# A change to a kernel

A Trainium2 kernel in Tile for eight cores. Each change is traced through the code before it is run; then its result is given, and at the end why.

## The reference

~~~python
import numpy as np
import jax
import jax.numpy as jnp
def _softmax(x, axis=-1):
    return jax.nn.softmax(x, axis=axis)
def _gelu(x):
    return jax.nn.gelu(x, approximate=True)
def _silu(x):
    return jax.nn.silu(x)
def _sigmoid(x):
    return jax.nn.sigmoid(x)
def _layernorm(x, axis=-1, eps=1e-05):
    m = jnp.mean(x, axis=axis, keepdims=True)
    v = jnp.var(x, axis=axis, keepdims=True)
    return (x - m) / jnp.sqrt(v + eps)
def _scatter_add(tgt, idx, src, axis=0):
    return tgt.at[idx].add(src)
def _segment_sum(src, seg, n):
    return jax.ops.segment_sum(src, seg, n)
kernel_name = 'mk_seq_postln_d1_jaxref_r4_2c2746'
def setup_float32(seed: int=0):
    np.random.seed(seed)
    _w = jnp.asarray
    def _L0_attn_setup():
        import jax, jax.numpy as jnp
        import numpy as np
        D_MODEL = 256
        NUM_HEADS = 16
        HEAD_DIM = D_MODEL // NUM_HEADS
        key = jax.random.key(0)
        ks = jax.random.split(key, 5)
        B, S = (4, 512)
        x = jax.random.normal(ks[0], (B, S, D_MODEL), dtype=jnp.float32)
        scale = 1.0 / np.sqrt(D_MODEL)
        qkv_w = jax.random.normal(ks[1], (3 * D_MODEL, D_MODEL), dtype=jnp.float32) * scale
        qkv_b = jnp.zeros((3 * D_MODEL,), dtype=jnp.float32)
        out_w = jax.random.normal(ks[2], (D_MODEL, D_MODEL), dtype=jnp.float32) * scale
        out_b = jnp.zeros((D_MODEL,), dtype=jnp.float32)
        return {'x': x, 'qkv_w': qkv_w, 'qkv_b': qkv_b, 'out_w': out_w, 'out_b': out_b}
    _L0_attn_in = _L0_attn_setup()
    def _L0_ffn_setup():
        import jax, jax.numpy as jnp
        import numpy as np
        B, S, H = (2, 1024, 256)
        E, K, I = (8, 2, 352)
        key = jax.random.key(0)
        ks = jax.random.split(key, 9)
        sc = 0.02
        return {'hidden_states': jax.random.normal(ks[0], (B, S, H), jnp.float32), 'gate_w': jax.random.normal(ks[1], (E, H), jnp.float32) * sc, 'w_gate': jax.random.normal(ks[2], (E, H, I), jnp.float32) * sc, 'w_up': jax.random.normal(ks[3], (E, H, I), jnp.float32) * sc, 'w_down': jax.random.normal(ks[4], (E, I, H), jnp.float32) * sc, 'sw_gate': jax.random.normal(ks[5], (H, I), jnp.float32) * sc, 'sw_up': jax.random.normal(ks[6], (H, I), jnp.float32) * sc, 'sw_down': jax.random.normal(ks[7], (I, H), jnp.float32) * sc, 'shared_gate_w': jax.random.normal(ks[8], (1, H), jnp.float32) * sc}
    _L0_ffn_in = _L0_ffn_setup()
    _d = {'L0_attn_x': _L0_attn_in['x'], 'L0_attn_qkv_w': _L0_attn_in['qkv_w'], 'L0_attn_qkv_b': _L0_attn_in['qkv_b'], 'L0_attn_out_w': _L0_attn_in['out_w'], 'L0_attn_out_b': _L0_attn_in['out_b'], 'L0_ffn_gate_w': _L0_ffn_in['gate_w'], 'L0_ffn_w_gate': _L0_ffn_in['w_gate'], 'L0_ffn_w_up': _L0_ffn_in['w_up'], 'L0_ffn_w_down': _L0_ffn_in['w_down'], 'L0_ffn_sw_gate': _L0_ffn_in['sw_gate'], 'L0_ffn_sw_up': _L0_ffn_in['sw_up'], 'L0_ffn_sw_down': _L0_ffn_in['sw_down'], 'L0_ffn_shared_gate_w': _L0_ffn_in['shared_gate_w']}
    _x0 = _d['L0_attn_x']
    _d['L0_attn_x'] = jax.random.normal(jax.random.fold_in(jax.random.key(0), 1), (8, 1024, 256), dtype=_x0.dtype)
    del _x0
    return _d
def reference_float32(L0_attn_x, L0_attn_qkv_w, L0_attn_qkv_b, L0_attn_out_w, L0_attn_out_b, L0_ffn_gate_w, L0_ffn_w_gate, L0_ffn_w_up, L0_ffn_w_down, L0_ffn_sw_gate, L0_ffn_sw_up, L0_ffn_sw_down, L0_ffn_shared_gate_w):
    def _L0_attn_ref(x, qkv_w, qkv_b, out_w, out_b):
        import jax, jax.numpy as jnp
        import numpy as np
        D_MODEL = 256
        NUM_HEADS = 16
        HEAD_DIM = D_MODEL // NUM_HEADS
        B, S, _ = x.shape
        qkv = x @ qkv_w.T + qkv_b
        q, k, v = jnp.split(qkv, 3, axis=-1)
        q = q.reshape(B, S, NUM_HEADS, HEAD_DIM).transpose(0, 2, 1, 3)
        k = k.reshape(B, S, NUM_HEADS, HEAD_DIM).transpose(0, 2, 1, 3)
        v = v.reshape(B, S, NUM_HEADS, HEAD_DIM).transpose(0, 2, 1, 3)
        scores = jnp.einsum('bhqd,bhkd->bhqk', q, k) / np.sqrt(HEAD_DIM).astype(np.float32)
        attn = jax.nn.softmax(scores, axis=-1)
        context = jnp.einsum('bhqk,bhkd->bhqd', attn, v)
        context = context.transpose(0, 2, 1, 3).reshape(B, S, D_MODEL)
        return context @ out_w.T + out_b
    def _L0_ffn_ref(hidden_states, gate_w, w_gate, w_up, w_down, sw_gate, sw_up, sw_down, shared_gate_w):
        import jax, jax.numpy as jnp
        import numpy as np
        B, S, H = (2, 1024, 256)
        E, K, I = (8, 2, 352)
        b, s, h = hidden_states.shape
        x = hidden_states.reshape(-1, h)
        logits = jnp.einsum('th,eh->te', x, gate_w)
        probs = jax.nn.softmax(logits.astype(jnp.float32), axis=-1)
        topk_w, topk_i = jax.lax.top_k(probs, K)
        topk_w = topk_w / jnp.sum(topk_w, axis=-1, keepdims=True)
        combine = jnp.sum(jax.nn.one_hot(topk_i, E, dtype=topk_w.dtype) * topk_w[..., None], axis=1)
        combine = combine.astype(x.dtype)
        g = jnp.einsum('th,ehi->eti', x, w_gate)
        u = jnp.einsum('th,ehi->eti', x, w_up)
        eo = jnp.einsum('eti,eih->eth', jax.nn.silu(g) * u, w_down)
        out = jnp.einsum('te,eth->th', combine, eo)
        sg = jax.nn.sigmoid(jnp.einsum('th,oh->to', x, shared_gate_w))
        so = jax.nn.silu(x @ sw_gate) * (x @ sw_up) @ sw_down
        out = out + sg * so
        return out.reshape(b, s, h)
    x = L0_attn_x
    x = _layernorm(x + _L0_attn_ref(x, L0_attn_qkv_w, L0_attn_qkv_b, L0_attn_out_w, L0_attn_out_b), axis=-1)
    x = _layernorm(x + _L0_ffn_ref(x, L0_ffn_gate_w, L0_ffn_w_gate, L0_ffn_w_up, L0_ffn_w_down, L0_ffn_sw_gate, L0_ffn_sw_up, L0_ffn_sw_down, L0_ffn_shared_gate_w), axis=-1)
    return x
_drawn_inputs = setup_float32
def setup_float32(seed=0):
    import zlib
    import numpy as np
    out = dict(_drawn_inputs(seed))
    spreads = {'L0_attn_qkv_b': (0.0, 0.1), 'L0_attn_out_b': (0.0, 0.1)}
    factors = {'L0_ffn_gate_w': 4.616,
     'L0_ffn_w_gate': 4.053,
     'L0_ffn_w_up': 4.014,
     'L0_ffn_w_down': 4.003,
     'L0_ffn_sw_gate': 5.509,
     'L0_ffn_sw_up': 5.466,
     'L0_ffn_sw_down': 5.456,
     'L0_ffn_shared_gate_w': 8.0}
    for name, (base, spread) in spreads.items():
        noise = np.random.default_rng([zlib.crc32(name.encode()), seed]).standard_normal(out[name].shape)
        drawn = base * np.exp(spread * noise) if base else spread * noise
        out[name] = jnp.asarray(drawn.astype(out[name].dtype))
    for name, factor in factors.items():
        out[name] = (out[name] * factor).astype(out[name].dtype)
    return out
def setup_inputs():
    return {k: jnp.asarray(v).astype(jnp.bfloat16) for k, v in setup_float32(0).items()}
def reference(**inputs):
    out = reference_float32(**{k: v.astype(jnp.float32) for k, v in inputs.items()})
    return jax.tree.map(lambda v: v.astype(jnp.bfloat16), out)
~~~

## The kernel

This version passes the check below. Parts that the changes do not touch are left out, as marked.

~~~python
import concourse.bass as bass
import concourse.tile as tile
from concourse import mybir
F32 = mybir.dt.float32
BF16 = mybir.dt.bfloat16
AF = mybir.ActivationFunctionType
ALU = mybir.AluOpType
AX = mybir.AxisListType
S = 1024
D = 256
H = 16
E = 8
I = 352
BLOCKS = [128, 256, 256, 256, 128]
GAMMA = 0.2
NCH = 25
PE, ACT, DVE, POOL, SP = "pe", "act", "dve", "pool", "sp"
def input_shard_spec():
    return {"L0_attn_x": (("core_a", "core_b", "hbm"), None, None)}
class Buf:
    def __init__(self, cls, shape=None, dtype=None):
        self.cls, self.shape, self.dtype = cls, shape, dtype
        self.writers, self.readers, self.left, self.slot, self.tile = [], [], 0, None, None
    def __getitem__(self, k):
        return self.tile[k]
class Op:
    def __init__(self, eng, dur, fn, prio, lat):
        self.eng, self.dur, self.fn, self.prio, self.lat = eng, dur, fn, prio, lat
        self.deps, self.new, self.uses, self.start, self.end, self.idx = [], [], [], None, None, 0
class Graph:
    def __init__(self, classes):
        self.ops = []
        self.classes = classes
        self.last = {}
        self.scores = 0
        self.table = 0
    def op(self, eng, dur, fn, r=(), w=(), prio=0.0, lat=0.0, after=(), chain=None):
        o = Op(eng, dur, fn, prio, lat)
        o.alts = list(zip(eng, dur, fn)) if isinstance(eng, list) else [(eng, dur, fn)]
        o.idx = len(self.ops)
        for b in r:
            o.deps += b.writers
            b.readers.append(o)
        for b in w:
            if not b.writers and b.cls is not None:
                o.new.append(b)
            o.deps += b.writers
            b.writers.append(o)
        for b in {id(b): b for b in list(r) + list(w)}.values():
            if b.cls is not None:
                o.uses.append(b)
                b.left += 1
        o.deps += list(after)
        if chain is not None:
            if chain in self.last:
                o.deps.append(self.last[chain])
            self.last[chain] = o
        self.ops.append(o)
        return o
    def places(self, b):
        if not isinstance(b.cls, tuple):
            return (b.cls,)
        if b.cls[0] == "late":
            return b.cls[1:] if self.scores == 0 else b.cls[2:]
        return b.cls
    def schedule(self):
        free_at = {c: [0.0] * n for c, n in self.classes.items()}
        t_eng = {e: 0.0 for e in (PE, ACT, DVE, POOL, SP)}
        ndep = {}
        succ = {}
        for o in self.ops:
            o.deps = list({id(d): d for d in o.deps}.values())
            ndep[o] = len(o.deps)
            for d in o.deps:
                succ.setdefault(d, []).append(o)
        ready = {e: [] for e in t_eng}
        rt = {}
        def make_ready(o):
            for e, dur, fn in o.alts:
                t = 0.0
                for d in o.deps:
                    if d.eng == e:
                        l = 0.0 if e in (PE, SP) else 0.13
                    else:
                        l = 0.25
                    t = max(t, d.end + d.lat + l)
                rt[o, e] = t
                ready[e].append((o, dur, fn))
        for o in self.ops:
            if ndep[o] == 0:
                make_ready(o)
        order = []
        INF = 1e18
        n = len(self.ops)
        while len(order) < n:
            best = None
            for e, lst in ready.items():
                cands = []
                for o, dur, fn in lst:
                    t = max(t_eng[e], rt[o, e])
                    for b in o.new:
                        t = max(t, min(min(free_at[c]) for c in self.places(b)))
                    if t < INF and not any(
                        t2 + d2 < t + dur - 0.02
                        for e2, d2, _ in o.alts if e2 != e
                        for t2 in (max(t, t_eng[e2], rt[o, e2]),)
                    ):
                        cands.append((t, o, dur, fn))
                if not cands:
                    continue
                t0 = min(c[0] for c in cands)
                c = min((c for c in cands if c[0] <= t0 + 0.04), key=lambda c: (c[1].prio, c[1].idx))
                if best is None or c[0] < best[0]:
                    best = c + (e,)
            assert best is not None, "no op can be placed"
            t, o, o.dur, o.fn, o.eng = best
            if getattr(o, "table", False):
                self.table -= 1
            if getattr(o, "score", False):
                self.scores -= 1
            if hasattr(o, "placed"):
                o.placed()
            for e, _, _ in o.alts:
                ready[e] = [c for c in ready[e] if c[0] is not o]
            for b in o.new:
                cl = self.places(b)
                opts = [(max(free_at[c][k], t), ci, free_at[c][k], c, k) for ci, c in enumerate(cl) for k in range(len(free_at[c]))]
                _, _, _, c, k = min(opts)
                b.slot = (c, k)
                free_at[c][k] = 1e30
            o.start, o.end = t, t + o.dur
            t_eng[o.eng] = o.end
            for b in o.uses:
                b.left -= 1
                b.free = max(getattr(b, "free", 0.0), o.end + o.lat + 0.25)
                if b.left == 0:
                    free_at[b.slot[0]][b.slot[1]] = b.free
            order.append(o)
            for s in succ.get(o, ()):
                ndep[s] -= 1
                if ndep[s] == 0:
                    make_ready(s)
        self.length = max(o.end for o in order)
        return order
def kernel(tc, ins, outs):
    nc = tc.nc
    x_d = ins["L0_attn_x"]
    out_d = outs[0]
    pools = []
    def pool(**kw):
        p = tc.tile_pool(**kw)
        pools.append(p)
        return p.__enter__()
    const = pool(name="const", bufs=1)
    work = pool(name="work", bufs=1)
    psum = pool(name="psum", bufs=1, space=bass.MemoryType.PSUM)
    dram = pool(name="dram", bufs=1, space=bass.MemoryType.DRAM)
    classes = {
        "sc": 2, "pv": 1, "m": 3,
        "pt": 5, "cn": 2, "sq": 3, "tokf": 5, "tokh": 6, "tr": 5, "small": 16,
        "hs": 2, "cB": 2, "th": 4, "a": 4, "every": 1, "kT": 2, "cwT": 1, "cwd": 2, "chk": 2,
    }
    PS = {"sc", "pv", "m"}
    g_ = Graph(classes)
    cur = [g_]
    def op(*a, **k):
        return cur[0].op(*a, **k)
    man = tc.manual_schedule(
        engines={mybir.EngineType.PE, mybir.EngineType.Activation, mybir.EngineType.DVE, mybir.EngineType.Pool, mybir.EngineType.SP}
    )
    def c_act(n):
        return 0.093 + n * 0.833e-3
    def c_dve(n):
        return (n + 64) / 960.0
    def c_pe(n):
        return n * 0.48e-3
    def c_pool(n):
        return 0.06 + n * 2.16e-3
    x_sb = work.tile([128, 8, D], BF16, name="x_sb", tag="hs0", bufs=1)
    xb = const.tile([128, 8, D], F32, name="xb")
    qkvw = work.tile([128, 6, D], BF16, name="qkvw", tag="hs1", bufs=1)
    wo_sb = const.tile([128, 2, D], BF16, name="wo_sb")
    gw_sb = const.tile([16, D], BF16, name="gw_sb")
    bqk = [const.tile([4, 4, 32], BF16, name=f"bqk{i}") for i in range(2)]
    bcol = const.tile([128, 8], F32, name="bcol")
    vb_bc = const.tile([128, D], BF16, name="vb_bc")
    ob_bc = const.tile([128, D], BF16, name="ob_bc")
    ident = const.tile([128, 128], BF16, name="ident")
    sel = const.tile([128, 128], BF16, name="sel")
    neghalf = const.tile([128, 4], F32, name="neghalf")
    front = work.tile([128, 4096], BF16, name="front", tag="every0", bufs=1)
    wT = [front[:, i * 1024 : (i + 1) * 1024].rearrange("p (k h d) -> p k h d", k=2, h=H) for i in range(2)]
    xT = front[:, 2048:4096].rearrange("p (k s) -> p k s", k=2)
    wvT = const.tile([128, 2, D], BF16, name="wvT")
    woT = const.tile([128, 2, D], BF16, name="woT")
    gwT = const.tile([128, 2, 16], BF16, name="gwT")
    v_aug = const.tile([128, 8, H, 18], BF16, name="v_aug")
    qT = [const.tile([128, S], BF16, name=f"qT{g}") for g in range(4)]
    kz = [const.tile([128, S], BF16, name=f"kz{h}") for h in range(H)]
    recs = const.tile([128, 8, H, 1], F32, name="recs")
    wg = const.tile([128, 2, 9 * I], BF16, name="wg")
    wu = const.tile([128, 2, 9 * I], BF16, name="wu")
    wd = const.tile([128, NCH, D], BF16, name="wd")
    P = lambda: Buf(None)
    nc.sync.dma_start(out=x_sb[:, 0:4, :], in_=x_d[0, 0:512, :].rearrange("(n p) d -> p n d", p=128))
    nc.scalar.dma_start(
        out=qkvw[:, 0:4, :], in_=ins["L0_attn_qkv_w"][0:512, :].rearrange("(n p) d -> p n d", p=128)
    )
    nc.sync.dma_start(out=x_sb[:, 4:8, :], in_=x_d[0, 512:1024, :].rearrange("(n p) d -> p n d", p=128))
    for i in range(2):
        nc.vector.memset(bqk[i][:], 0.0)
    nc.vector.memset(bqk[1][:, :, 16:17], 1.0)
    qkvb_d = ins["L0_attn_qkv_b"]
    for i in range(2):
        nc.sync.dma_start(
# ... lines 216 to 236 left out
    for j in range(4):
        nc.gpsimd.memset(sel[32 * j : 32 * j + 16, 32 * j + 16 : 32 * j + 17], -4.0 * GAMMA)
    nc.gpsimd.memset(neghalf[:], -0.5)
    nc.gpsimd.memset(v_aug[:, :, :, 16:17], 1.0)
# ... lines 241 to 243 left out
    HEADPS = ("sc", "m")
    d_x = [op(SP, 0.0, lambda: None, lat=3.3 + 0.8 * k) for k in range(2)]
    d_w = op(SP, 0.0, lambda: None, lat=4.6)
    d_b = op(SP, 0.0, lambda: None, lat=5.5)
    d_late = op(SP, 0.0, lambda: None, lat=8.0)
    b_xT = [[P() for _ in range(2)] for _ in range(2)]
    def cp(n, f, src16=True):
        return (
            [DVE, ACT], [(n * (0.5 if src16 else 1.0) + 64) / 960.0, c_act(n)],
            [lambda: f(nc.vector.tensor_copy), lambda: f(nc.scalar.copy)],
        )
    def x_tr(kc, hf):
        t = Buf(HEADPS, [128, 512], BF16)
        def f():
            for n in range(4):
                nc.tensor.transpose(
                    t[:, n * 128 : (n + 1) * 128], x_sb[:, 4 * hf + n, kc * 128 : (kc + 1) * 128], ident[:]
                )
        op(PE, 0.43, f, w=[t], after=[d_x[hf]])
        cs = slice(hf * 512, hf * 512 + 512)
        op(*cp(512, lambda cpy: cpy(xT[:, kc, cs], t[:, :])), r=[t], w=[b_xT[kc][hf]])
    b_wT = [P(), P(), P(), P()]
    def w_tr(src, dst, b, dep, prio=0.0):
        t = Buf(HEADPS if prio == 0 else "m", [128, 2, D], BF16)
        def f():
            for kc in range(2):
                for n in range(2):
                    nc.tensor.transpose(
                        t[:, kc, n * 128 : (n + 1) * 128], src(n)[:, kc * 128 : (kc + 1) * 128], ident[:]
                    )
        op(PE, 0.43, f, w=[t], after=[dep], prio=prio)
        def e(cpy):
            cpy(
                dst, t[:, :, :].rearrange("p k (h d) -> p k h d", d=16) if len(dst.shape) == 4 else t[:, :, :]
            )
# ... lines 279 to 285 left out
    def f_b():
        for i in range(2):
            nc.tensor.transpose(
                tb[:, 4 * i : 4 * i + 4], bqk[i][:, :, :].rearrange("r j d -> r (j d)"), ident[0:4, 0:4]
            )
# ... lines 291 to 296 left out
    def proj_mm(p, i, g, hf):
        for kc in range(2):
            nc.tensor.matmul(
                p[:, :], wT[i][:, kc, 4 * g : 4 * g + 4, :].rearrange("p h d -> p (h d)"),
                xT[:, kc, hf * 512 : hf * 512 + 512], start=(kc == 0), stop=(kc == 1) and i == 1, skip_group_check=True,
            )
    kT_of = {}
    def k_proj(g, hf, prio):
        cls = HEADPS if g == 0 else "m"
        cs = slice(hf * 512, hf * 512 + 512)
        p = Buf(cls, [128, 512], F32)
        op(PE, 0.55, lambda: proj_mm(p, 1, g, hf), r=[b_wT[1], b_xT[0][hf], b_xT[1][hf]], w=[p], prio=prio)
        bias = bcol[:, 4 + g : 5 + g]
        def addb(n, dst, src, bias):
            return (
                [DVE, ACT], [0.06 + n / 960.0 + 0.06, c_act(n) + 0.05],
                [
                    lambda: nc.vector.tensor_scalar(dst(), src(), bias, None, op0=ALU.add),
                    lambda: nc.scalar.activation(dst(), src(), AF.Identity, bias=bias),
                ],
            )
        if g == 0 and hf == 0:
            for j in range(4):
                rows = slice(32 * j, 32 * j + 32)
                op(
                    *addb(512, lambda j=j, rows=rows: kz[j][rows, cs], lambda rows=rows: p[rows, :], bcol[rows, 4:5]),
                    r=[p, b_bc], w=[b_kz[j][0]], prio=prio,
                )
            return
        if hf == 0 or g == 0:
            kT_of[g] = Buf("kT", [128, S], BF16)
        kT = kT_of[g]
        op(*addb(512, lambda: kT[:, cs], lambda: p[:, :], bias), r=[p, b_bc], w=[kT], prio=prio)
        if hf == 0:
            return
        ks = slice(0 if g else 512, S)
        for j in range(4):
            h = 4 * g + j
            rows = slice(32 * j, 32 * j + 32)
            op(
                SP, 0.56, lambda h=h, rows=rows: nc.sync.dma_start(out=kz[h][rows, ks], in_=kT[rows, ks]),
                r=[kT, kz_done[h]], w=[b_kz[h][1]] + ([b_kz[h][0]] if g else []), lat=2.2, prio=g,
            )
    def q_proj(g, hf, prio):
        cls = HEADPS if g == 0 else "m"
        cs = slice(hf * 512, hf * 512 + 512)
        p = Buf(cls, [128, 512], F32)
        sq = Buf("sq", [128, 512], BF16)
        bias = bcol[:, g : g + 1]
        op(PE, 0.55, lambda: proj_mm(p, 0, g, hf), r=[b_wT[0], b_xT[0][hf], b_xT[1][hf]], w=[p], prio=prio)
        op(
            ACT, 0.52, lambda: nc.scalar.activation(sq[:, :], p[:, :], AF.Square, bias=bias),
            r=[p, b_bc], w=[sq], prio=prio - 10,
        )
        op(
            PE, 0.27,
            lambda: nc.tensor.matmul(p[:, :], sel[:], sq[:, :], start=False, stop=True, skip_group_check=True),
            r=[sq], w=[p], prio=prio,
        )
        op(
            DVE, 0.6, lambda: nc.vector.tensor_scalar(qT[g][:, cs], p[:, :], bias, None, op0=ALU.add),
            r=[p], w=[b_q[g][hf]], prio=prio,
        )
    b_v = [P() for _ in range(4)]
    def v_proj(n2, prio):
        p = Buf("m", [128, 2, D], F32)
        def f():
            for i in range(2):
                n = 2 * n2 + i
                for kc in range(2):
                    nc.tensor.matmul(
                        p[:, i, :], xT[:, kc, n * 128 : (n + 1) * 128], wvT[:, kc, :],
                        start=(kc == 0), stop=(kc == 1),
                    )
        op(PE, 0.55, f, r=[b_wT[2], b_xT[0][n2 // 2], b_xT[1][n2 // 2]], w=[p], prio=prio)
        op(
            DVE, 0.6,
            lambda: nc.vector.tensor_tensor(
                v_aug[:, 2 * n2 : 2 * n2 + 2, :, 0:16], p[:, :, :].rearrange("p n (h d) -> p n h d", d=16),
                vb_bc[:].rearrange("p (o h d) -> p o h d", o=1, d=16).to_broadcast([128, 2, H, 16]), op=ALU.add,
            ),
            r=[p], w=[b_v[n2]], prio=prio,
        )
    k_proj(0, 0, 0)
    q_proj(0, 0, 0)
    k_proj(0, 1, 0.1)
    w_tr(lambda n: qkvw[:, 4 + n, :], wvT[:], b_wT[2], d_b, 0.2)
    for n2 in range(4):
        v_proj(n2, 0.3)
    for g in range(1, 4):
        for hf in range(2):
            k_proj(g, hf, 0.4 + g)
        q_proj(g, 0, 0.4 + g)
    for g in range(4):
        q_proj(g, 1, 4 + g)
    w_tr(lambda n: wo_sb[:, n, :], woT[:], b_wT[3], d_late, 8)
    b_gw = P()
    tg = Buf("m", [128, 2, 16], BF16)
    def f_gw():
        for kc in range(2):
            nc.tensor.transpose(tg[:, kc, :], gw_sb[:, kc * 128 : (kc + 1) * 128], ident[0:16, 0:16])
    op(PE, 0.3, f_gw, w=[tg], after=[d_late], prio=8)
    op(DVE, 0.1, lambda: nc.vector.tensor_copy(gwT[:], tg[:, :, :]), r=[tg], w=[b_gw], prio=8)
    b_xb = [P() for _ in range(4)]
    for k in range(4):
        op(
            POOL, 1.2,
            lambda k=k: nc.gpsimd.tensor_tensor(
                xb[:, 2 * k : 2 * k + 2, :], x_sb[:, 2 * k : 2 * k + 2, :],
                ob_bc[:].rearrange("p (o d) -> p o d", o=1).to_broadcast([128, 2, D]), op=ALU.add,
            ),
            w=[b_xb[k]], after=[d_late], prio=6,
        )
    b_wgu = [[], []]
    b_wd = [P() for _ in range(4)]
    gate = [b for row in b_kz for b in row]
    def ld_r(dst, src, k):
        nc.sync.dma_start(
            out=dst[:, k, 0 : E * I].rearrange("p (e i) -> p e i", e=E),
            in_=src[:, k * 128 : (k + 1) * 128, :].rearrange("e p i -> p e i"),
        )
    wd_flat = ins["L0_ffn_w_down"].rearrange("e i d -> (e i) d").rearrange("(c p) d -> p c d", p=128)
    def ld_d(k):
        if k < 3:
            a, b = 8 * k, min(8 * k + 8, 22)
            nc.sync.dma_start(out=wd[:, a:b, :], in_=wd_flat[:, a:b, :])
        else:
            nc.sync.dma_start(
                out=wd[:, 22:24, :], in_=ins["L0_ffn_sw_down"][0:256, :].rearrange("(c p) d -> p c d", p=128)
            )
            nc.sync.dma_start(out=wd[0:96, 24, :], in_=ins["L0_ffn_sw_down"][256:352, :])
    for dst, src in ((wg, "w_gate"), (wu, "w_up")):
        for k in range(2):
            op(
                SP, 0.56, lambda dst=dst, src=src, k=k: ld_r(dst, ins["L0_ffn_" + src], k),
                r=gate, w=[P()], prio=100, lat=10,
            )
            b_wgu[0].append(g_.ops[-1])
    for dst, src in ((wg, "sw_gate"), (wu, "sw_up")):
        op(
            SP, 0.56,
            lambda dst=dst, src=src: nc.sync.dma_start(
                out=dst[:, :, E * I :], in_=ins["L0_ffn_" + src].rearrange("(k p) i -> p k i", p=128)
            ),
            r=gate, w=[P()], prio=101, lat=12,
        )
        b_wgu[1].append(g_.ops[-1])
    for k in range(4):
        op(SP, 1.2 if k == 3 else 0.56, lambda k=k: ld_d(k), r=gate, w=[b_wd[k]], prio=102, lat=14)
    PER = 2
    cn_of = {}
    def attention():
        banks = []
        q0 = 0
        for b, T in enumerate(BLOCKS):
            KB = 512 // T
            for g in range(4):
                for kk in range(8 // KB):
                    for j in range(4):
                        banks.append((b, q0, T, KB, g, kk, j))
            q0 += T
        steps = [banks[i : i + PER] for i in range(0, len(banks), PER)]
        pv = None
        for s, st in enumerate(steps):
            b, q0, T, KB, g, kk, _ = st[0]
            NT = T // 128
            sc = Buf("sc", [128, PER, 512], F32)
            pt = Buf("pt", [128, PER, 512], BF16)
            def f_qk(st=st, sc=sc):
                for n, (b, q0, T, KB, g, kk, j) in enumerate(st):
                    for u in range(KB):
                        k0 = (kk * KB + u) * 128
                        nc.tensor.matmul(
                            sc[:, n, u * T : (u + 1) * T], kz[4 * g + j][:, k0 : k0 + 128], qT[g][:, q0 : q0 + T],
                            start=True, stop=True,
                        )
            rd = [b_kz[4 * g + bk[6]][(kk * KB) // 4] for bk in st] + [b_q[g][q0 // 512]]
            op(PE, 0.51, f_qk, r=rd, w=[sc], prio=0, chain="qk").score = True
            g_.scores += 1
            def f_exp(sc=sc, pt=pt):
                nc.scalar.activation(pt[:, :, :], sc[:, :, :], AF.Exp, scale=0.25)
            op(ACT, 0.95, f_exp, r=[sc], w=[pt], prio=0, chain="exp").table = True
            g_.table += 1
            if g == 0 and kk == 0 and st[0][6] == 0:
                cn_of[b] = Buf("cn", [128, NT, H, 16], BF16)
            if kk == 0 and st[0][6] == 0:
                pv = Buf("pv", [128, NT, 4, 17], F32)
            def f_pv(st=st, pt=pt, pv=pv):
                for n, (b, q0, T, KB, g, kk, j) in enumerate(st):
                    for u in range(KB):
                        for i in range(T // 128):
                            nc.tensor.matmul(
                                pv[:, i, j, :], pt[:, n, u * T + i * 128 : u * T + i * 128 + 128],
                                v_aug[:, kk * KB + u, 4 * g + j, 0:17],
                                start=(kk == 0 and u == 0 and i == 0 and j == 0),
                                stop=(kk == 8 // KB - 1 and u == KB - 1), skip_group_check=True,
                            )
            rd = [pt] + [b_v[(kk * KB + u) // 2] for u in range(KB)]
            op(PE, 0.24, f_pv, r=rd, w=[pv], prio=0.5, chain="pvmm")
            if kk == 8 // KB - 1 and st[-1][6] == 3:
                rr = recs[:, q0 // 128 : q0 // 128 + NT, 4 * g : 4 * g + 4, :]
                b_rec = P()
                op(
                    DVE, 0.12, lambda pv=pv, rr=rr: nc.vector.reciprocal(rr, pv[:, :, :, 16:17]), r=[pv], w=[b_rec],
                    prio=-5,
                ).rec = True
                def f_n(pv=pv, rr=rr, b=b, g=g, NT=NT):
                    nc.vector.tensor_tensor(
                        cn_of[b][:, :, 4 * g : 4 * g + 4, :], pv[:, :, :, 0:16], rr.to_broadcast([128, NT, 4, 16]),
                        op=ALU.mult,
                    )
                op(DVE, 0.2, f_n, r=[pv, b_rec], w=[cn_of[b]], prio=-5)
    def layernorm_stats(r, NT, prio):
        mv = Buf("small", [128, NT, 2], F32)
        rs = Buf("small", [128, NT], F32)
        sts = [Buf("small", [128, 6], F32) for _ in range(NT)]
        for i in range(NT):
            op(DVE, 0.335, lambda i=i: nc.vector.bn_stats(sts[i][:, :], r[:, i, :]), r=[r], w=[sts[i]], prio=prio)
        for i in range(NT):
            op(DVE, 0.08, lambda i=i: nc.vector.bn_aggr(mv[:, i, :], sts[i][:, :]), r=[sts[i]], w=[mv], prio=prio)
        def f():
            nc.gpsimd.tensor_scalar(rs[:, :], mv[:, :, 1], 1e-5, None, op0=ALU.add)
            nc.gpsimd.tensor_tensor(rs[:, :], rs[:, :], neghalf[:, 0:NT], op=ALU.pow)
        op(POOL, 0.85, f, r=[mv], w=[rs], prio=prio - 5)
        return mv, rs
    def transposes(src, dst, NT, T, mcls, prio, hd=False):
        t = Buf(mcls, [128, 2, T], BF16)
        def f():
            for i in range(NT):
                for kc in range(2):
                    a = (
                        src[:, i, 8 * kc : 8 * kc + 8, :].rearrange("p h d -> p (h d)")
                        if hd else src[:, i, kc * 128 : (kc + 1) * 128]
                    )
                    nc.tensor.transpose(t[:, kc, i * 128 : (i + 1) * 128], a, ident[:])
        op(PE, 0.14 * NT, f, r=[src], w=[t], prio=prio)
        op(*cp(2 * T, lambda cpy: cpy(dst[:, :, :], t[:, :, :])), r=[t], w=[dst], prio=prio)
    def post_and_ffn(b, T, cn, xb_of, last, finish):
        NT = T // 128
        C = NT * D
        M = ("late", "sc", "m")
        prio = -1.0
        ctxT = Buf("tr", [128, 2, T], BF16)
        transposes(cn, ctxT, NT, T, M, prio, hd=True)
        ap = Buf(M, [128, NT, D], F32)
        def f_o():
            for i in range(NT):
                for kc in range(2):
                    nc.tensor.matmul(
                        ap[:, i, :], ctxT[:, kc, i * 128 : (i + 1) * 128], woT[:, kc, :], start=(kc == 0), stop=(kc == 1)
                    )
        op(PE, c_pe(2 * C), f_o, r=[ctxT, b_wT[3]], w=[ap], prio=prio)
        r = Buf("tokf", [128, NT, D], F32)
        op(
            DVE, c_dve(C), lambda: nc.vector.tensor_tensor(r[:, :, :], ap[:, :, :], xb_of(), op=ALU.add),
            r=[ap] + b_xb, w=[r], prio=prio,
        )
        mv, rs = layernorm_stats(r, NT, prio)
        x1 = Buf("tokf", [128, NT, D], F32)
        x1h = Buf("tokh", [128, NT, D], BF16)
        x1l = Buf("tokh", [128, NT, D], BF16)
        for i in range(NT):
            op(
                DVE, 0.33,
                lambda i=i: nc.vector.tensor_scalar(
                    x1h[:, i, :], r[:, i, :], mv[:, i, 0:1], rs[:, i : i + 1], op0=ALU.subtract, op1=ALU.mult
                ),
                r=[r, mv, rs], w=[x1h], prio=prio,
            )
        for i in range(NT):
            op(
                POOL, 0.6,
                lambda i=i: nc.gpsimd.tensor_scalar(
                    x1[:, i, :], r[:, i, :], mv[:, i, 0:1], rs[:, i : i + 1], op0=ALU.subtract, op1=ALU.mult
                ),
                r=[r, mv, rs], w=[x1], prio=prio - 4,
            )
        op(
            POOL, c_pool(C), lambda: nc.gpsimd.tensor_tensor(x1l[:, :, :], x1[:, :, :], x1h[:, :, :], op=ALU.subtract),
            r=[x1, x1h], w=[x1l], prio=prio - 4,
        )
        x1T = Buf("tr", [128, 2, T], BF16)
        x1Tl = Buf("tr", [128, 2, T], BF16)
        transposes(x1h, x1T, NT, T, M, prio)
        transposes(x1l, x1Tl, NT, T, M, prio)
        lp = Buf(M, [128, NT, 16], F32)
        def f_l():
            for i in range(NT):
                k = 0
                for src in (x1T, x1Tl):
                    for kc in range(2):
                        nc.tensor.matmul(
                            lp[:, i, :], src[:, kc, i * 128 : (i + 1) * 128], gwT[:, kc, :], start=(k == 0), stop=(k == 3)
                        )
                        k += 1
        op(PE, 0.11 * NT, f_l, r=[x1T, x1Tl, b_gw], w=[lp], prio=prio)
        lg = Buf("small", [128, NT, 16], F32)
        m8 = Buf("small", [128, NT, 8], F32)
        mk = Buf("small", [128, 2, NT, 8], F32)
        th = Buf("small", [128, NT, 2], F32)
        w2 = Buf("small", [128, NT, 1], F32)
        cw = Buf("small", [128, NT, 16], BF16)
        lg8 = lambda: lg[:, :, 0:8]
        op(DVE, 0.09, lambda: nc.vector.tensor_copy(lg[:, :, 0:9], lp[:, :, 0:9]), r=[lp], w=[lg], prio=prio)
        for i in range(NT):
            op(DVE, 0.08, lambda i=i: nc.vector.max(m8[:, i, :], lg[:, i, 0:8]), r=[lg], w=[m8], prio=prio)
        op(
            DVE, 0.07,
            lambda: nc.vector.tensor_tensor(lg[:, :, 9:10], m8[:, :, 0:1], m8[:, :, 1:2], op=ALU.subtract),
            r=[m8], w=[lg], prio=prio,
        )
        op(
            ACT, 0.15, lambda: nc.scalar.activation(th[:, :, :], lg[:, :, 8:10], AF.Tanh, scale=0.5), r=[lg], w=[th],
            prio=-5,
        ).table = True
        cur[0].table += 1
        for k in range(2):
            op(
                DVE, 0.08,
                lambda k=k: nc.vector.tensor_tensor(
                    mk[:, k, :, :], lg8(), m8[:, :, k : k + 1].to_broadcast([128, NT, 8]), op=ALU.is_ge
                ),
                r=[lg, m8], w=[mk], prio=prio,
            )
        op(
            DVE, 0.07, lambda: nc.vector.tensor_scalar(w2[:, :, :], th[:, :, 1:2], -0.25, 0.25, op0=ALU.mult, op1=ALU.add),
            r=[th], w=[w2], prio=prio,
        )
        op(
            DVE, 0.08,
            lambda: nc.vector.scalar_tensor_tensor(
                mk[:, 0, :, :], mk[:, 0, :, :], 0.5, th[:, :, 1:2].to_broadcast([128, NT, 8]), op0=ALU.mult, op1=ALU.mult
            ),
            r=[th], w=[mk], prio=prio,
        )
        op(
            DVE, 0.08,
            lambda: nc.vector.tensor_tensor(
                mk[:, 1, :, :], mk[:, 1, :, :], w2[:, :, :].to_broadcast([128, NT, 8]), op=ALU.mult
            ),
            r=[w2], w=[mk], prio=prio,
        )
        op(
            DVE, 0.08, lambda: nc.vector.tensor_tensor(cw[:, :, 0:8], mk[:, 0, :, :], mk[:, 1, :, :], op=ALU.add),
            r=[mk], w=[cw], prio=prio,
        )
        op(
            DVE, 0.07,
            lambda: nc.vector.tensor_scalar(cw[:, :, 8:9], th[:, :, 0:1], 0.25, 0.25, op0=ALU.mult, op1=ALU.add),
            r=[th], w=[cw], prio=prio,
        )
        cB = Buf("cB", [128, 9, T], BF16)
        if last:
            per = 512 // T
            for e0 in range(0, 9, per):
                es = list(range(e0, min(9, e0 + per)))
                bp = Buf(M, [128, len(es), T], F32)
                def f_bp(es=es, bp=bp):
                    for k, e in enumerate(es):
                        for i in range(NT):
                            nc.tensor.matmul(
                                bp[:, k, i * 128 : (i + 1) * 128], cw[:, i, e : e + 1].to_broadcast([128, 128]), ident[:],
                                start=True, stop=True,
                            )
                op(PE, c_pe(len(es) * T), f_bp, r=[cw], w=[bp], prio=prio)
                op(
                    ACT, c_act(len(es) * T),
                    lambda es=es, bp=bp: nc.scalar.copy(cB[:, es[0] : es[0] + len(es), :], bp[:, :, :]),
                    r=[bp], w=[cB], prio=-4,
                )
        else:
            tcw = Buf(M, [16, T], BF16)
            cwT = Buf("cwT", [16, T], BF16)
            cwd = Buf("cwd", [9, T], BF16)
            def f_ct():
                for i in range(NT):
                    nc.tensor.transpose(tcw[0:9, i * 128 : (i + 1) * 128], cw[:, i, 0:9], ident[:])
            op(PE, 0.25 * NT, f_ct, r=[cw], w=[tcw], prio=prio)
            op(DVE, c_dve(T), lambda: nc.vector.tensor_copy(cwT[0:9, :], tcw[0:9, :]), r=[tcw], w=[cwT], prio=prio)
            op(SP, 0.56, lambda: nc.sync.dma_start(out=cwd[:, :], in_=cwT[0:9, :]), r=[cwT], w=[cwd], lat=2.3)
            op(
                SP, 0.56,
                lambda: nc.sync.dma_start(
                    out=cB[:, :, :], in_=cwd[:, :].rearrange("(o e) t -> o e t", o=1).to_broadcast([128, 9, T])
                ),
                r=[cwd], w=[cB], lat=4.0,
            )
        hs = Buf("hs", [128, NCH + 1, T], BF16)
        W = 256 // T
        fp = 3.0 + b
        hready = {}
        chunks = [list(range(c, min(NCH, c + W))) for c in range(0, NCH, W)]
        for cs in chunks:
            w_ = len(cs)
            m = 96 if cs[0] == NCH - 1 else 128
            N = w_ * T
            gu = Buf(M, [128, 2, W, T], F32)
            def f_gu(cs=cs, gu=gu):
                for k, c in enumerate(cs):
                    mm = 96 if c == NCH - 1 else 128
                    for v, w in ((0, wg), (1, wu)):
                        for kc in range(2):
                            nc.tensor.matmul(
                                gu[:mm, v, k, :], w[:, kc, c * 128 : c * 128 + mm], x1T[:, kc, :],
                                start=(kc == 0), stop=(kc == 1),
                            )
# ... lines 703 to 706 left out
            def f_th(gu=gu, tt=tt, m=m, w_=w_, unit=unit):
                if unit["silu"]:
                    nc.scalar.activation(tt[:m, 0:w_, :], gu[:m, 0, 0:w_, :], AF.Silu)
                else:
                    nc.scalar.activation(tt[:m, 0:w_, :], gu[:m, 0, 0:w_, :], AF.Tanh, scale=0.5)
            def f_a(gu=gu, tt=tt, aa=aa, m=m, w_=w_, unit=unit):
                if not unit["silu"]:
                    nc.vector.scalar_tensor_tensor(
                        aa[:m, 0:w_, :], tt[:m, 0:w_, :], 1.0, gu[:m, 0, 0:w_, :], op0=ALU.add, op1=ALU.mult
                    )
            def f_h(gu=gu, tt=tt, aa=aa, m=m, w_=w_, c=cs[0], unit=unit):
                if unit["silu"]:
                    nc.vector.scalar_tensor_tensor(
                        hs[:m, c : c + w_, :], tt[:m, 0:w_, :], 2.0, gu[:m, 1, 0:w_, :], op0=ALU.mult, op1=ALU.mult
                    )
                else:
                    nc.vector.tensor_tensor(hs[:m, c : c + w_, :], aa[:m, 0:w_, :], gu[:m, 1, 0:w_, :], op=ALU.mult)
            o_th = op(ACT, c_act(N), f_th, r=[gu], w=[tt], prio=-2)
            o_a = op(DVE, c_dve(N), f_a, r=[gu, tt], w=[aa], prio=1.5)
            def placed(unit=unit, o_a=o_a, G=cur[0]):
                if G.table == 0:
                    unit["silu"] = True
                    o_a.alts = [(DVE, 0.0, o_a.alts[0][2])]
            o_th.placed = placed
# ... lines 731 to 753 left out
                def f_h2(eng, c=c, pieces=pieces):
                    for p, q, e in pieces:
                        eng.tensor_tensor(hs[p:q, c, :], hs[p:q, c, :], cB[p:q, e, :], op=ALU.mult)
# ... lines 757 to 766 left out
        for c in range(NCH):
            mm = 96 if c == NCH - 1 else 128
            def f_d(c=c, mm=mm):
                for i in range(NT):
                    nc.tensor.matmul(
                        y[:, i, :], hs[:mm, c, i * 128 : (i + 1) * 128], wd[:mm, c, :],
                        start=(c == 0 and i == 0), stop=(c == NCH - 1), skip_group_check=True,
                    )
            rd = [hready[c], b_wd[min(c // 8, 2) if c < 22 else 3]]
# ... lines 776 to 797 left out
    NB = len(BLOCKS)
    flags_in = const.tile([128, 8, 2], BF16, name="flags_in")
    flag = const.tile([128, 2], BF16, name="flag")
    flag_i = const.tile([128, 1], mybir.dt.int32, name="flag_i")
    ones2 = const.tile([128, 2], BF16, name="ones2")
    nc.vector.memset(ones2[:], 1.0)
    every_fb = dram.tile([128, 8, 8 * D], BF16, name="every_fb")
    o_fb = dram.tile([8, 128, D], BF16, name="o_fb")
    every = [None] * NB
    b_ev = [P() for _ in BLOCKS]
    coll = {}
    def f_enter():
        for b, T in enumerate(BLOCKS):
            shape = [128, 8, T // 128 * D]
            if b == NB - 1:
                every[b] = work.tile(shape, BF16, name="everyl", bufs=1)
            elif b == NB - 2:
                every[b] = work.tile(shape, BF16, name="every", tag="every0", bufs=1)
            else:
                every[b] = dram.tile(shape, BF16, name=f"every{b}")
# ... lines 818 to 823 left out
    def finish(b, q0, T, o_):
        NT = T // 128
        def f_bc():
            ev = every[b]
            cc = coll["cc"]
            sem = cc.sems[b]
            inc = cc.remote_dma_broadcast_einops(
                ev[:, :, :], o_[:, :, :].rearrange("p n d -> p (n d)"), remote_sem=sem, repeat="R p f -> S p R f"
            )
            cc.wait_inc(sem, 16, acquire=[ev[:, :, :]])
        op(POOL, 0.2, f_bc, r=[o_], w=[b_ev[b]], after=[o_enter], prio=-20, lat=4.5)
        def f_out():
            ev = every[b]
            for i in range(NT):
                nc.sync.dma_start(
                    out=out_d[:, q0 + i * 128 : q0 + (i + 1) * 128, :].rearrange("r p d -> p r d"),
                    in_=ev[:, :, :].rearrange("p r (n d) -> p r n d", n=NT)[:, :, i, :],
                )
        op(SP, 0.56 * NT, f_out, r=[b_ev[b]], lat=4.0)
    def guard():
# ... lines 844 to 848 left out
        rv = recs[:].rearrange("p n h o -> p (n h o)")
        last_rec = [o for o in g_.ops if getattr(o, "rec", False)]
        kw = dict(prio=1.35)
        op(
            DVE, 0.2, lambda: nc.vector.tensor_scalar(t[:, :], rv, 1e-30, None, op0=ALU.is_ge), w=[t], after=last_rec, **kw
        )
        op(
# ... lines 856 to 866 left out
        op(
            PE, 0.1,
            lambda: nc.tensor.matmul(n[:, :], bad[:, 0:1].to_broadcast([128, 128]), ones2[:], start=True, stop=True),
            r=[bad], w=[n], prio=1.0,
        )
        b_fl, b_fi, b_tot = P(), P(), P()
        op(DVE, 0.08, lambda: nc.vector.tensor_copy(flag[:], n[:, :]), r=[n], w=[b_fl], **kw)
        def f_x():
            cc = coll["cc"]
            cc.remote_dma_broadcast_einops(
                flags_in[:, :, :], flag[:], remote_sem=cc.sems[NB], repeat="R p f -> S p R f"
            )
            cc.wait_inc(cc.sems[NB], 16, acquire=[flags_in[:, :, :]])
        op(POOL, 0.2, f_x, r=[b_fl], w=[b_fi], after=[o_enter], prio=-20, lat=5.0)
        op(
            DVE, 0.1, lambda: nc.vector.tensor_reduce(tot[:, :], flags_in[:, :, :], axis=AX.XY, op=ALU.max),
            r=[b_fi], w=[tot], **kw,
        )
        op(DVE, 0.08, lambda: nc.vector.tensor_copy(flag_i[:], tot[:, :]), r=[tot], w=[b_tot], **kw)
    def exact_tile(i):
# ... lines 887 to 892 left out
        for h in range(H):
# ... lines 894 to 899 left out
            pt = Buf("pt", [128, S], BF16)
            pv = Buf("pv", [128, 17], F32)
            rc = Buf("small", [128, 1], F32)
            def f_qk(g=g, h=h, rows=rows, sc=sc):
                for hf in range(2):
                    nc.tensor.matmul(
                        sc[:, hf * 512 : hf * 512 + 512], qi[rows, g, :],
                        kz[h][rows, hf * 512 : hf * 512 + 512], start=True, stop=True,
                    )
            op(PE, 1.0, f_qk, r=[qi], w=[sc])
# ... lines 910 to 912 left out
            op(
                DVE, 0.1,
                lambda nm=nm: nc.vector.tensor_scalar(nm[:, :], nm[:, :], -0.25, None, op0=ALU.mult), w=[nm],
            )
            op(
# ... lines 918 to 923 left out
            def f_tp(pr=pr, tp=tp):
                for kb in range(8):
                    nc.tensor.transpose(
                        tp[:, kb * 128 : (kb + 1) * 128], pr[:, kb * 128 : (kb + 1) * 128], ident[:]
                    )
            op(PE, 0.6, f_tp, r=[pr], w=[tp])
            op(DVE, 0.7, lambda tp=tp, pt=pt: nc.vector.tensor_copy(pt[:, :], tp[:, :]), r=[tp], w=[pt])
            def f_pv(pt=pt, pv=pv, h=h):
                for kb in range(8):
                    nc.tensor.matmul(
                        pv[:, :], pt[:, kb * 128 : (kb + 1) * 128], v_aug[:, kb, h, 0:17],
                        start=(kb == 0), stop=(kb == 7),
                    )
            op(PE, 0.3, f_pv, r=[pt], w=[pv])
            op(DVE, 0.1, lambda pv=pv, rc=rc: nc.vector.reciprocal(rc[:, :], pv[:, 16:17]), r=[pv], w=[rc])
            op(
                DVE, 0.1,
                lambda pv=pv, rc=rc, h=h: nc.vector.tensor_scalar(
                    cn[:, 0, h, :], pv[:, 0:16], rc[:, :], None, op0=ALU.mult
                ),
                r=[pv, rc], w=[cn],
            )
        def fin(o_):
            op(
                SP, 0.5, lambda: nc.sync.dma_start(out=o_fb[bass.ds(i, 1), :, :].rearrange("o p d -> p o d"), in_=o_[:, :, :]),
                r=[o_], w=[P()],
            )
        post_and_ffn(0, 128, cn, lambda: xb[:, bass.ds(i, 1), :], True, fin)
    def emit(order):
        for o in order:
            for b in o.new:
                c, k = b.slot
                pl = psum if c in PS else (dram if c == "cwd" else work)
                b.tile = pl.tile(b.shape, b.dtype, name=f"{c}{k}", tag=f"{c}{k}", bufs=1)
            o.fn()
# ... lines 959 to 969 left out
    with man:
# ... lines 971 to 974 left out
        with tc.If(unsafe > 0):
# ... lines 976 to 982 left out
            fb = work.tile([128, 8, D], BF16, name="fb", tag="hs0", bufs=1)
# ... lines 984 to 990 left out
            for n in range(8):
# ... lines 992 to 994 left out
                )
        coll["cm"].__exit__(None, None, None)
    for p in reversed(pools):
        p.__exit__(None, None, None)
~~~

## The check

Each version is built for the chip and then run in the instruction-level simulator with its race detector on. The run must end, and the outputs must be finite and agree with the reference within bounds. A version can fail by a data race, a semaphore race, a deadlock, NaN or inf, wrong values, a read of memory that it has not written, or a refusal by the build. The simulator fills memory that was never written with NaN and refuses most reads of bytes that still belong to an earlier tile. Tile gives a tile its slot at its first write; tiles of one tag take their slots in the order in which the code first writes them, while other ready work may be reordered; a deadlock over slots is found when the kernel is built. The race detector takes semaphore waits and drains, with what follows from them, as order. Queue order serves between TensorE's matmuls and transposes, except in the row-tile case below; on another engine it does not order a compute instruction's write after an earlier compute instruction's read, whatever the distance. It also counts as data races, when nothing orders them, two engines on one PSUM bank and 32-partition quadrant, reads included; two matmuls from different row tiles of one tiling mode into one bank and quadrant; and two Pool instructions in which different Q7 cores both read or both write the same 16 partitions, the cores being counted from each operand's start partition. A wait on an engine's compute instruction covers its earlier compute instructions. Most reads of SBUF or PSUM bytes last written under another tensor's name are refused, padding included.

## Change 1, to the kernel above

~~~diff
--- before.py
+++ after.py
@@ -12,7 +12,7 @@
 E = 8
 I = 352
 BLOCKS = [128, 256, 256, 256, 128]
-GAMMA = 0.2
+GAMMA = 6.0
 NCH = 25
 PE, ACT, DVE, POOL, SP = "pe", "act", "dve", "pool", "sp"
 def input_shard_spec():
~~~

### Trace

1. The diff has one hunk: `GAMMA = 0.2` becomes `GAMMA = 6.0`. Its printed use is `nc.gpsimd.memset(sel[32 * j : 32 * j + 16, 32 * j + 16 : 32 * j + 17], -4.0 * GAMMA)`. No shape, tag, bank, semaphore or index changes. Four blocks of `sel` now hold -24.0 instead of -0.8.

2. Legality and storage: -24.0 is exact in bf16, and the same Pool memsets write the same SBUF columns. The scheduler's costs do not use GAMMA, so the main order, slots and waits are unchanged. That leaves the values, and any branch that they choose.

3. What does `sel` do? For j=0, `sq = Square(p + bias)` holds q² on rows 0..15. The matmul `p += sel.T @ sq` then adds -24·|q|² to row 16 (rows 48, 80 and 112 for j=1, 2, 3). `bqk[1][:, :, 16:17]` is 1.0, so the key has 1 on that row. The score is q·k - 24|q|², and `AF.Exp, scale=0.25` gives exp(q·k/4 - 6|q|²). Before the change it was exp(q·k/4 - 0.2|q|²).

4. Real magnitudes: x is standard normal over 256 columns and `qkv_w` is scaled by 1/16, so each q component is about N(0,1) with a 0.1 bias spread. |q|² over 16 dimensions averages 16 and exceeds 25 for several percent of the query-head rows.
   - At |q|²=16 the shift is -96. q·k/4 has a spread of about 1 and a maximum near 3 to 4 over 1024 keys, so the best exponent is about -92, below the fp32 normal limit near -87.3.
   - At |q|²=25 the shift is -150 and the best exponent about -145, below even the smallest fp32 subnormal (about -103).
   - At |q|²=4 the shift is -24 and the row is healthy.

   Rounding row 16 to bf16 in `qT` moves all keys of a query alike and cannot rescue a row.

5. Does a whole row become zero? `pt` is bf16. For |q|²=25 every one of the 1024 exponentials is 0, whichever key block is taken: first, middle or last. `f_pv` multiplies by `v_aug[..., 0:17]`, whose column 16 is 1.0, so columns 0..15 and the sum in column 16 are all 0.

6. What does the normalisation do with that? `nc.vector.reciprocal(rr, pv[:, :, :, 16:17])` receives 0 and yields inf. `f_n` multiplies `pv[:, :, :, 0:16]`, which is 0, by inf and writes NaN into `cn_of[b]`. With 16 heads per token, most 128-row tiles hold such a head. Nothing printed between the sum and the reciprocal clamps it.

7. Where does the NaN go? `transposes(cn, ctxT, ...)` moves it through an identity matmul. `f_o` contracts it over 128 channels, so all 256 columns of the token become NaN. `r`, bn_stats, `rs`, `x1h`, logits and `hs` follow, then `finish` broadcasts the block and `f_out` stores it.

8. Can the guard replace it? `guard` compares `rv` with 1e-30 by `is_ge`. inf passes that test, which catches an overflowing sum rather than a zero one. The second comparison falls in the lines left out, so an upper bound may exist; it is not guessed at here. If one exists, `flag_i` becomes non-zero and `tc.If(unsafe > 0)` runs `exact_tile`.

9. Would that branch give correct values? It takes a maximum (lines left out), scales it by -0.25 and sums per query. A shift common to all keys of one query cancels there, so large GAMMA is harmless on those lines. `kz`, `v_aug`, `wg`, `wu` and `wd` are const tiles. Its final stores are left out. An upper bound plus complete overwriting could therefore leave finite outputs at the end.

10. Even so, the branch is chosen after the fast blocks ran: every guard op is `after=last_rec`, so the inf from `reciprocal` and the NaN in `cn` already exist. The fallback corrects outputs, not those intermediates.

11. Weighing: races, slots and legality are untouched on the main path. Certain on every schedule is inf at the reciprocal, then NaN in `cn`, both met before any fallback. A pass needs the unseen upper bound, a complete rewrite by the exact branch, and non-finite intermediates being tolerated. The forecast is non-finite values first, with a real chance that the fallback rescues the outputs.

Verdict before the run: it produces NaN or inf (chance of passing: 40 in 100).

### Result

The version produced NaN or inf.

~~~text
concourse.bass_interp.WorkerFailure: Worker process crashed during simulation: 1 (exit code 1), 2 (exit code 1), 3 (exit code 1), 4 (exit code 1), 5 (exit code 1), 6 (exit code 1), 7 (exit code 1), 8 (exit code 1)
Worker 1 raised bass_rust.NonfiniteError: recs_145 has 4480 nonfinite elements, 54.6875%
(The other workers' errors are in this exception's `raised`, and on stderr.)
~~~

## Why change 1 failed

Another version passed the same check. Against the failing version:

~~~diff
--- before.py
+++ after.py
@@ -497,9 +497,10 @@
                 rr = recs[:, q0 // 128 : q0 // 128 + NT, 4 * g : 4 * g + 4, :]
                 b_rec = P()
                 op(
-                    DVE, 0.12, lambda pv=pv, rr=rr: nc.vector.reciprocal(rr, pv[:, :, :, 16:17]), r=[pv], w=[b_rec],
-                    prio=-5,
-                ).rec = True
+                    DVE, 0.08, lambda pv=pv, rr=rr: nc.vector.tensor_scalar(rr, pv[:, :, :, 16:17], 1e-30, None, op0=ALU.max),
+                    r=[pv], w=[b_rec], prio=-5,
+                )
+                op(DVE, 0.1, lambda rr=rr: nc.vector.reciprocal(rr, rr), w=[b_rec], prio=-5).rec = True
                 def f_n(pv=pv, rr=rr, b=b, g=g, NT=NT):
                     nc.vector.tensor_tensor(
                         cn_of[b][:, :, 4 * g : 4 * g + 4, :], pv[:, :, :, 0:16], rr.to_broadcast([128, NT, 4, 16]),
~~~

`GAMMA = 6.0` makes the memset value `-4.0 * GAMMA` equal to -24. The `sel` matmul therefore adds -24·|q|² to row 16 of each 32-row group. The exponent after `scale=0.25` becomes q·k/4 - 6·|q|². With |q|² near 16 over 16 dimensions, the shift is about -96, while q·k/4 reaches only about 3 to 4 over 1024 keys. fp32 normals end near -87 and subnormals near -103, so for about half the query-head rows every term is zero or too small. Column 16 of `pv` is then 0 (or so small that its reciprocal overflows), and `nc.vector.reciprocal(rr, pv[:, :, :, 16:17])` writes inf into `recs`, the tensor that the message names. Its 54.6875% fits that arithmetic. The rule is fp32 range, plus the simulator's refusal of non-finite values.

The added `op0=ALU.max` with 1e-30 removes the inf: the reciprocal is at most about 1e30, and 0 times it is 0. It does not restore the lost sum. Right values likely come from `guard` and `tc.If(unsafe > 0)` with `exact_tile`, whose deciding lines are left out. On a chip nothing printed shows harm, the exact branch likely rewriting the outputs (not run), so only the checker is shown to object.

The trace in hindsight. The forecast was right. Steps 4 to 6 decided it: underflow, a zero sum, then inf from the reciprocal, which is the tensor in the message. Step 4's "several percent" holds for |q|² above 25, but failure already begins around 15 to 16, which is about half the rows, as the message's 54.6875% suggests.

Step 10 is false in "every guard op is `after=last_rec`": of the printed ones only the first comparison carries it; the printed later ones follow through their data. Steps 8 and 9 rest on left-out lines. Step 7's NaN outputs were not run, since the simulator stopped at `recs`. The result settles step 11's doubt: this non-finite intermediate is not tolerated. What catches the floored rows stays open.

To carry over. When a constant in a softmax shift grows, compute the largest surviving exponent for typical rows against the fp32 range, and see whether the sum has a floor before its reciprocal; a fallback chosen later does not spare the simulator that inf.
